# Two residual LoRA layers with per-batch adapters, using float32r high/low splits

A Trainium2 kernel in raw Bass, and a series of changes to it. Each change is traced through the code, then its result is given.

For each of 8 batches the kernel adds a rank-16 adapter product to x, giving y, and then adds a 2048x2048 linear layer with bias and a second rank-16 adapter of y. The sync engine loads x groups, weights and adapter tables. The scalar engine copies most operands into a float32r high part, the vector engine subtracts to get the low part, and the tensor engine multiplies the parts into PSUM. While the 16 output steps of batch n run, the x splits, rank projections and y windows of batch n + 1 are interleaved with them, using two alternating sets of `act_hi` and `act_lo`. Order rests on counting semaphores: each producer raises a count and each consumer waits for a number computed from batch, chunk and window.

## The reference

~~~python
import numpy as np
import jax
import jax.numpy as jnp
def _softmax(x, axis=-1):
    return jax.nn.softmax(x, axis=axis)
def _gelu(x):
    return jax.nn.gelu(x, approximate=True)
def _silu(x):
    return jax.nn.silu(x)
def _sigmoid(x):
    return jax.nn.sigmoid(x)
def _layernorm(x, axis=-1, eps=1e-05):
    m = jnp.mean(x, axis=axis, keepdims=True)
    v = jnp.var(x, axis=axis, keepdims=True)
    return (x - m) / jnp.sqrt(v + eps)
def _scatter_add(tgt, idx, src, axis=0):
    return tgt.at[idx].add(src)
def _segment_sum(src, seg, n):
    return jax.ops.segment_sum(src, seg, n)
kernel_name = 'mk_cond_resid_d2_seqx_r2_60581c'
def setup_inputs(seed: int=0):
    np.random.seed(seed)
    _w = jnp.asarray
    def _rec_inputs():
        import jax
        import jax.numpy as jnp
        _rk = jax.random.key(seed)
        x = -7.109e-05 + 0.9999 * jax.random.normal(jax.random.fold_in(_rk, 1), (8, 512, 2048), jnp.float32)
        _lenS = 512 - jax.random.randint(jax.random.fold_in(_rk, 7), (8,), 0, max(1, 512 // 4) + 1, jnp.int32)
        _lenS2 = 512 - jax.random.randint(jax.random.fold_in(_rk, 8), (8,), 0, max(1, 512 // 4) + 1, jnp.int32)
        itok_B_4_50 = jax.random.randint(jax.random.fold_in(_rk, 11), (8,), 4, 51, jnp.int32)
        itok_B_0_23 = jax.random.randint(jax.random.fold_in(_rk, 12), (8,), 0, 24, jnp.int32)
        return (x, itok_B_4_50, itok_B_0_23)
    x, itok_B_4_50, itok_B_0_23 = _rec_inputs()
    def _L0_cond_setup():
        import jax, jax.numpy as jnp
        import numpy as np
        RANK = 16
        ALPHA = 16.0
        SCALING = ALPHA / RANK
        key = jax.random.key(seed)
        k1, k2, k3, k4 = jax.random.split(key, 4)
        batch, n_tok, d_in, d_out, n_adapters, rank = (8, 1024, 2048, 2048, 64, RANK)
        x = jax.random.normal(k1, (batch, n_tok, d_in), dtype=jnp.float32)
        A = jax.random.normal(k2, (n_adapters, d_out, rank), dtype=jnp.float32) * 0.02
        B = jax.random.normal(k3, (n_adapters, rank, d_in), dtype=jnp.float32)
        adapter_ids = jax.random.randint(k4, (batch,), 0, n_adapters, dtype=jnp.int32)
        return {'x': x, 'A': A, 'B': B, 'adapter_ids': adapter_ids}
    _L0_cond_all = _L0_cond_setup()
    _L0_cond_in = {k: v for k, v in _L0_cond_all.items() if k in ('A', 'B')}
    del _L0_cond_all
    def _L1_cond_setup():
        import jax, jax.numpy as jnp
        import numpy as np
        R = 16
        ALPHA = 32
        SCALING = ALPHA / R
        SLOTS = 32
        IN_F = 2048
        OUT_F = 2048
        B, T = (8, 512)
        key = jax.random.key(seed)
        k1, k2, k3, k4, k5, k6 = jax.random.split(key, 6)
        x = jax.random.normal(k1, (B, T, IN_F), dtype=jnp.float32)
        adapter_mapping = jax.random.randint(k2, (B,), 0, SLOTS, dtype=jnp.int32)
        W = jax.random.normal(k3, (OUT_F, IN_F), dtype=jnp.float32) * 0.02
        b = jax.random.normal(k4, (OUT_F,), dtype=jnp.float32) * 0.02
        lora_As = jax.random.normal(k5, (SLOTS, IN_F, R), dtype=jnp.float32) * 0.02
        lora_Bs = jax.random.normal(k6, (SLOTS, R, OUT_F), dtype=jnp.float32) * 0.02
        return {'x': x, 'adapter_mapping': adapter_mapping, 'W': W, 'b': b, 'lora_As': lora_As, 'lora_Bs': lora_Bs}
    _L1_cond_all = _L1_cond_setup()
    _L1_cond_in = {k: v for k, v in _L1_cond_all.items() if k in ('W', 'b', 'lora_As', 'lora_Bs')}
    del _L1_cond_all
    return {'x': x, 'itok_B_4_50': itok_B_4_50, 'itok_B_0_23': itok_B_0_23, 'L0_cond_A': _L0_cond_in['A'], 'L0_cond_B': _L0_cond_in['B'], 'L1_cond_W': _L1_cond_in['W'], 'L1_cond_b': _L1_cond_in['b'], 'L1_cond_lora_As': _L1_cond_in['lora_As'], 'L1_cond_lora_Bs': _L1_cond_in['lora_Bs']}
def reference(x, itok_B_4_50, itok_B_0_23, L0_cond_A, L0_cond_B, L1_cond_W, L1_cond_b, L1_cond_lora_As, L1_cond_lora_Bs):
    import jax
    import jax.numpy as jnp
    def _L0_cond_ref(x, A, B, adapter_ids):
        import jax, jax.numpy as jnp
        import numpy as np
        RANK = 16
        ALPHA = 16.0
        SCALING = ALPHA / RANK
        B_req = B[adapter_ids]
        A_req = A[adapter_ids]
        Bx = jnp.einsum('bni,bri->bnr', x, B_req)
        out = jnp.einsum('bnr,bor->bno', Bx, A_req)
        return out * SCALING
    def _L1_cond_ref(x, adapter_mapping, W, b, lora_As, lora_Bs):
        import jax, jax.numpy as jnp
        import numpy as np
        R = 16
        ALPHA = 32
        SCALING = ALPHA / R
        SLOTS = 32
        IN_F = 2048
        OUT_F = 2048
        B, T = (8, 512)
        base_out = jnp.einsum('bti,oi->bto', x, W) + b
        A = lora_As[adapter_mapping]
        Bm = lora_Bs[adapter_mapping]
        lora_h = jnp.einsum('bti,bir->btr', x, A)
        lora_out = jnp.einsum('btr,bro->bto', lora_h, Bm)
        return base_out + lora_out * SCALING
    x = x + _L0_cond_ref(x, L0_cond_A, L0_cond_B, itok_B_4_50)
    x = x + _L1_cond_ref(x, itok_B_0_23, L1_cond_W, L1_cond_b, L1_cond_lora_As, L1_cond_lora_Bs)
    return x
_drawn_inputs = setup_inputs
def setup_inputs(seed=0):
    import zlib
    import numpy as np
    out = dict(_drawn_inputs(seed))
    spreads = {}
    factors = {'L1_cond_b': 8.0}
    for name, (base, spread) in spreads.items():
        noise = np.random.default_rng([zlib.crc32(name.encode()), seed]).standard_normal(out[name].shape)
        drawn = base * np.exp(spread * noise) if base else spread * noise
        out[name] = jnp.asarray(drawn.astype(out[name].dtype))
    for name, factor in factors.items():
        out[name] = (out[name] * factor).astype(out[name].dtype)
    return out
~~~

## The kernel

This version passes the check below.

~~~python
from contextlib import ExitStack
import concourse.bass as bass
from concourse import mybir
F32 = mybir.dt.float32
F32R = mybir.dt.float32r
I32 = mybir.dt.int32
ALU = mybir.AluOpType
ACT = mybir.ActivationFunctionType
P = 128
NB = 8
T = 512
D = 2048
C = D // P
R = 16
REP = P // R
Q = 4
QC = C // Q
SCALE1 = 32.0 / R
XG = 2
XSLOTS = 4
DMA = 16
X_PAIRS = 2
Y_PAIR = 3
PAIRS = C // 2
WINDOWS = C // 2
GROUPS = [slice(32 * g, 32 * (g + 1)) for g in range(4)]
HALVES = [slice(0, P // 2), slice(P // 2, P)]
def build(nc, x, ids0, ids1, a0, a0_down, b0, w, bias, a1, b1, eye, copies_of, out):
    with ExitStack() as ctx:
        def sb(name, shape, dt):
            return ctx.enter_context(nc.sbuf_tensor(name, shape, dt))
        def bank(name):
            return ctx.enter_context(nc.psum_tensor(name, [P, T], F32))
        def sem(name):
            return ctx.enter_context(nc.semaphore(name))
        act_hi = [sb(f"act_hi{i}", [P, C, T], F32R) for i in range(2)]
        act_lo = [sb(f"act_lo{i}", [P, C, T], F32R) for i in range(2)]
        x_stage = sb("x_stage", [P, XSLOTS, XG, T], F32)
        y_sum = sb("y_sum", [P, 2, T], F32)
        w_raw = [sb(f"w_raw{i}", [P, C + 1, P], F32) for i in range(2)]
        w_hi = sb("w_hi", [P, C + 1, P], F32R)
        w_lo = sb("w_lo", [P, C, P], F32R)
        b0_raw = sb("b0_raw", [P, C, R], F32)
        a1_raw = sb("a1_raw", [P, C, R], F32)
        a0_raw = sb("a0_raw", [P, C, R], F32)
        down = sb("down", [P, C, 4, 2, R], F32R)
        cross = sb("cross", [P, 4, 2, R], F32R)
        cross_small = sb("cross_small", [R, R], F32)
        copier = sb("copier", [R, P], F32)
        up0_raw = sb("up0_raw", [P, D], F32)
        up0 = sb("up0", [P, 2, 2, P], F32R)
        identity_raw = y_sum[:, 0, 0:P]
        identity = sb("identity", [P, P], F32R)
        rank0 = sb("rank0", [P, T], F32R)
        rank1 = [sb(f"rank1_{i}", [P, T], F32R) for i in range(2)]
        out_stage = [sb(f"out_stage{i}", [P, T], F32) for i in range(2)]
        bias_sb = sb("bias_sb", [P, C], F32)
        ids_sb = sb("ids_sb", [1, 2, NB], I32)
        acc = [bank(f"acc{i}") for i in range(2)]
        up_ps = [bank(f"up_ps{i}") for i in range(4)]
        down_ps = bank("down_ps")
        cross_ps = bank("cross_ps")
        ids_loaded = sem("ids_loaded")
        bias_loaded = sem("bias_loaded")
        identity_loaded = sem("identity_loaded")
        w_loaded = [sem(f"w_loaded{i}") for i in range(2)]
        x_loaded = [sem(f"x_loaded{i}") for i in range(XSLOTS)]
        x_rest_loaded = [sem(f"x_rest_loaded{i}") for i in range(XSLOTS)]
        b0_loaded = sem("b0_loaded")
        a1_loaded = sem("a1_loaded")
        a0_loaded = sem("a0_loaded")
        up0_loaded = sem("up0_loaded")
        w_hi_ready = sem("w_hi_ready")
        w_ready = sem("w_ready")
        quarter_done = sem("quarter_done")
        out_part = sem("out_part")
        out_ready = sem("out_ready")
        out_stored = [sem(f"out_stored{i}") for i in range(2)]
        x_hi_ready = sem("x_hi_ready")
        x_ready = sem("x_ready")
        down_hi_ready = sem("down_hi_ready")
        down_ready = sem("down_ready")
        down_done = sem("down_done")
        cross_done = sem("cross_done")
        cross_read = sem("cross_read")
        copies_done = sem("copies_done")
        copier_loaded = sem("copier_loaded")
        cross_hi_ready = sem("cross_hi_ready")
        cross_ready = sem("cross_ready")
        cross_zeroed = sem("cross_zeroed")
        rank1_done = sem("rank1_done")
        rank0_hi_ready = sem("rank0_hi_ready")
        rank0_ready = sem("rank0_ready")
        rank1_hi_ready = sem("rank1_hi_ready")
        rank1_ready = sem("rank1_ready")
        up0_hi_ready = sem("up0_hi_ready")
        up0_ready = sem("up0_ready")
        up0_done = sem("up0_done")
        y_part = sem("y_part")
        y_sum_ready = sem("y_sum_ready")
        y_hi_ready = sem("y_hi_ready")
        y_ready = sem("y_ready")
        block = ctx.enter_context(nc.Block())
        def first_x_stage(g):
            if g < XSLOTS:
                return x_stage[:, g], x_loaded[g]
            g -= XSLOTS
            half = w_raw[g // 2][:, 0:C, :].rearrange("p (g i k) f -> p g i (k f)", g=2, i=XG)
            return half[:, g % 2], x_rest_loaded[g]
        def f32(ap):
            return ap.bitcast(F32)
        def batches(eng, batch):
            with eng.Fori(0, NB // 2 - 1) as i:
                batch(2 * i, 0, True)
                batch(2 * i + 1, 1, True)
            batch(NB - 2, 0, True)
            batch(NB - 1, 1, False)
        @block.sync
        def _(sp):
            def load_w(n, o, s, k, first=False):
                if not first:
                    sp.wait_ge(w_ready, Q * (2 * k + s - 1))
                sp.dma_start(w_raw[s][:, 0:C, :],
                             w[bass.ds(o, 1)].rearrange("u p c f -> (u p) c f")).then_inc(w_loaded[s], DMA)
                a = sp.value_load(ids_sb[0:1, 1, bass.ds(n, 1)], min_val=0, max_val=b1.shape[0] - 1)
                sp.dma_start(
                    w_raw[s][:, C, :],
                    b1[bass.ds(a, 1), bass.ds(o, 1)].rearrange("u v r f -> (u v) r f")
                    .broadcast_to([REP, R, P])).then_inc(w_loaded[s], DMA)
            def load_x(m, g, first=False):
                if not first:
                    sp.wait_ge(x_ready, C * m + XG * (g - XSLOTS + 1))
                dst, loaded = first_x_stage(g) if first else (x_stage[:, g % XSLOTS], x_loaded[g % XSLOTS])
                sp.dma_start(dst, x[bass.ds(m, 1), :, XG * g:XG * (g + 1)]
                             .rearrange("u p c t -> (u p) c t")).then_inc(loaded, DMA)
            def store(n, j, s):
                t = C * n + 2 * j + s
                sp.wait_ge(out_ready, t + 1)
                sp.dma_start(out[bass.ds(t, 1)].rearrange("u p t -> (u p) t"),
                             out_stage[s][:, :]).then_inc(out_stored[s], DMA)
            def adapter(layer, m, table):
                a = sp.value_load(ids_sb[0:1, layer, bass.ds(m, 1)], min_val=0, max_val=table.shape[0] - 1)
                return table[bass.ds(a, 1)]
            def load_down(m, first=False):
                source = adapter(0, m, b0)
                if not first:
                    sp.wait_ge(down_ready, m)
                sp.dma_start(b0_raw[:, :, :], source.rearrange("u p c r -> (u p) c r")).then_inc(b0_loaded, DMA)
                source = adapter(1, m, a1)
                if not first:
                    sp.wait_ge(cross_done, m)
                sp.dma_start(a1_raw[:, :, :], source.rearrange("u p c r -> (u p) c r")).then_inc(a1_loaded, DMA)
                source = adapter(0, m, a0_down)
                sp.dma_start(a0_raw[:, :, :], source.rearrange("u p c r -> (u p) c r")).then_inc(a0_loaded, DMA)
            def load_up0(m, first=False):
                source = adapter(0, m, a0)
                if not first:
                    sp.wait_ge(up0_ready, WINDOWS * m)
                sp.dma_start(up0_raw[:, :], source.broadcast_to([REP, R, D]))\
                  .then_inc(up0_loaded, DMA)
            sp.dma_start(ids_sb[:, 0, :], ids0).then_inc(ids_loaded, DMA)
            sp.dma_start(ids_sb[:, 1, :], ids1).then_inc(ids_loaded, DMA)
            for g in range(2):
                load_x(0, g, first=True)
            sp.wait_ge(ids_loaded, 2 * DMA)
            load_down(0, first=True)
            for g in range(2, C // XG):
                load_x(0, g, first=True)
            load_up0(0, first=True)
            sp.dma_start(identity_raw, eye).then_inc(identity_loaded, DMA)
            sp.dma_start(copier[:, :], copies_of).then_inc(copier_loaded, DMA)
            sp.wait_ge(x_ready, 3 * C // 4)
            load_w(0, 0, 0, 0, first=True)
            sp.wait_ge(x_ready, C)
            load_w(0, 1, 1, 0, first=True)
            sp.dma_start(bias_sb[:, :], bias).then_inc(bias_loaded, DMA)
            for g in range(2):
                load_x(1, g)
            load_down(1)
            load_up0(1)
            def batch(n, par, ahead):
                m = n + 1
                def pair(j, x_groups=((), ()), fresh=False):
                    for s in range(2):
                        if not fresh:
                            load_w(n, 2 * (j + 1) + s, s, PAIRS * n + j + 1)
                        elif ahead:
                            load_w(m, s, s, PAIRS * m)
                        for g in x_groups[s]:
                            load_x(m, g)
                        store(n, j, s)
                if ahead:
                    pair(0, ((2, 3), (4, 5)))
                    pair(1, ((6, 7), ()))
                    with sp.Fori(2, PAIRS - 1) as j:
                        pair(j)
                else:
                    with sp.Fori(0, PAIRS - 1) as j:
                        pair(j)
                more = not isinstance(n, int)
                if more:
                    load_down(n + 2)
                    load_up0(n + 2)
                pair(PAIRS - 1, fresh=True)
                if more:
                    for g in range(2):
                        load_x(n + 2, g)
            for s in range(2):
                sp.sem_inc(out_stored[s], DMA)
            batches(sp, batch)
            for s in range(2):
                sp.wait_ge(out_stored[s], DMA * (NB * PAIRS + 1))
        @block.tensor
        def _(pe):
            def multiply_quarter(s, q, par):
                for c in range(QC * q, QC * (q + 1)):
                    pe.matmul(acc[s][:, :], w_hi[:, c, :], act_hi[par][:, c, :], start=(c == 0), stop=False)
                    pe.matmul(acc[s][:, :], w_hi[:, c, :], act_lo[par][:, c, :], start=False, stop=False)
                    mm = pe.matmul(acc[s][:, :], w_lo[:, c, :], act_hi[par][:, c, :],
                                   start=False, stop=(c == C - 1))
                mm.then_inc(quarter_done, 1)
            def step(n, o, s, par, between={}):
                t = C * n + o
                pe.wait_ge(out_part, t + 1)
                for q in range(Q):
                    pe.wait_ge(w_ready, Q * t + q + 1)
                    if q == Q - 1:
                        pe.wait_ge(rank1_ready, n + 1)
                        pe.matmul(acc[s][:, :], w_hi[:, C, :], rank1[par][:, :], start=False, stop=False)
                    multiply_quarter(s, q, par)
                    if q in between:
                        between[q]()
            def down_project(m, par):
                pe.wait_ge(down_ready, m + 1)
                for c in range(C):
                    if c % QC == 0:
                        pe.wait_ge(x_ready, C * m + c + QC)
                    weights = down[:, c, :, :, :].rearrange("p g h r -> p (g h r)")
                    pe.matmul(down_ps[:, :], weights, act_hi[par][:, c, :], start=(c == 0), stop=False)
                    mm = pe.matmul(down_ps[:, :], weights, act_lo[par][:, c, :], start=False, stop=(c == C - 1))
                mm.then_inc(down_done, 1)
                pe.wait_ge(a0_loaded, DMA * (m + 1))
                pe.wait_ge(a1_loaded, DMA * (m + 1))
                for c in range(C):
                    mm = pe.matmul(cross_ps[0:R, 0:R], a0_raw[:, c, :], a1_raw[:, c, :],
                                   start=(c == 0), stop=(c == C - 1))
                mm.then_inc(cross_done, 1)
            def copy_cross(m):
                pe.wait_ge(cross_read, m + 1)
                pe.matmul(cross_ps[:, 0:R], copier[:, :], cross_small[:, :], start=True, stop=True)\
                  .then_inc(copies_done, 1)
            def add_cross(m):
                pe.wait_ge(rank0_ready, m + 1)
                pe.wait_ge(cross_ready, m + 1)
                pe.matmul(down_ps[:, :], cross[:, :, :, :].rearrange("p g h r -> p (g h r)"), rank0[:, :],
                          start=False, stop=True, skip_group_check=True).then_inc(rank1_done, 1)
            def up_project(m, i, s):
                k = 2 * i + s
                pe.wait_ge(rank0_ready, m + 1)
                pe.wait_ge(up0_ready, WINDOWS * m + k + 1)
                pe.wait_ge(y_part, C * m + 2 * (k - 1))
                for u in range(2):
                    pe.matmul(up_ps[2 * s + u][:, :], up0[:, s, u, :], rank0[:, :], start=True, stop=True)\
                      .then_inc(up0_done, 1)
            def first_up_project(k):
                pe.wait_ge(rank0_ready, 1)
                pe.wait_ge(up0_ready, k + 1)
                if k >= 2:
                    pe.wait_ge(y_ready, 2 * (k - 1))
                for u in range(2):
                    ps = up_ps[2 * (k % 2) + u]
                    pe.matmul(ps[:, :], up0[:, k % 2, u, :], rank0[:, :], start=True, stop=False)
                    pe.matmul(ps[:, :], identity[:, :], act_lo[0][:, 2 * k + u, :], start=False, stop=False)
                    pe.matmul(ps[:, :], identity[:, :], act_hi[0][:, 2 * k + u, :], start=False, stop=True)\
                      .then_inc(up0_done, 1)
            down_project(0, 0)
            first_up_project(0)
            pe.wait_ge(copier_loaded, DMA)
            copy_cross(0)
            first_up_project(1)
            add_cross(0)
            for q in range(Q):
                if q < Q - 1:
                    first_up_project(2 * q + 2)
                    first_up_project(2 * q + 3)
                pe.wait_ge(w_ready, q + 1)
                pe.wait_ge(y_ready, QC * (q + 1))
                if q == Q - 1:
                    pe.wait_ge(rank1_ready, 1)
                    pe.matmul(acc[0][:, :], w_hi[:, C, :], rank1[0][:, :], start=False, stop=False)
                multiply_quarter(0, q, 0)
            def batch(n, par, ahead, started=False):
                m = n + 1
                def pair(j, window=None):
                    for s in range(2):
                        up = {} if window is None else {1: lambda: up_project(m, window, s)}
                        step(n, 2 * j + s, s, par, up)
                if not ahead:
                    with pe.Fori(0, PAIRS) as j:
                        pair(j)
                    return
                if started:
                    step(n, 1, 1, par)
                    pair(1)
                else:
                    with pe.Fori(0, X_PAIRS) as j:
                        pair(j)
                step(n, 4, 0, par)
                down_project(m, 1 - par)
                step(n, 5, 1, par, {0: lambda: copy_cross(m), 1: lambda: add_cross(m)})
                with pe.Fori(0, PAIRS // 2) as i:
                    pair(Y_PAIR + i, window=i)
                pair(PAIRS - 1)
            batch(0, 0, True, started=True)
            batch(1, 1, True)
            with pe.Fori(1, NB // 2 - 1) as i:
                batch(2 * i, 0, True)
                batch(2 * i + 1, 1, True)
            batch(NB - 2, 0, True)
            batch(NB - 1, 1, False)
        @block.scalar
        def _(act):
            def split_w(q, s, k):
                if q == 0:
                    act.wait_ge(w_loaded[s], 2 * DMA * (k + 1))
                end = QC * (q + 1) + (q == Q - 1)
                act.activation(w_hi[:, QC * q:end, :], w_raw[s][:, QC * q:end, :], ACT.Copy)\
                   .then_inc(w_hi_ready, 1)
            def step(n, j, s, auxiliary=(), last=False):
                o = 2 * j + s
                t = C * n + o
                for q in range(Q):
                    if q < len(auxiliary) and auxiliary[q]:
                        auxiliary[q]()
                    if not last:
                        act.wait_ge(quarter_done, Q * t + q + 1)
                        split_w(q, 1 - s, PAIRS * n + j + s)
            def split_down(m, first=False):
                act.wait_ge(b0_loaded, DMA * (m + 1))
                act.wait_ge(a1_loaded, DMA * (m + 1))
                if not first:
                    act.wait_ge(down_done, m)
                for g in range(4):
                    ins = act.activation(down[:, :, g, 0, :], (b0_raw, a1_raw)[g // 2][:, :, :], ACT.Copy)
                ins.then_inc(down_hi_ready, 1)
            def split_x(c, source, loaded, k, par):
                act.wait_ge(loaded, DMA * (k + 1))
                act.activation(act_hi[par][:, bass.ds(c, 1), :].rearrange("p u t -> p (u t)"),
                               source, ACT.Copy).then_inc(x_hi_ready, 1)
            def split_rank0(m):
                act.wait_ge(down_done, m + 1)
                for rows in HALVES:
                    ins = act.activation(rank0[rows, :], down_ps[HALVES[0], :], ACT.Copy)
                ins.then_inc(rank0_hi_ready, 1)
            def read_cross(m):
                act.wait_ge(cross_done, m + 1)
                act.activation(cross_small[:, :], cross_ps[0:R, 0:R], ACT.Copy).then_inc(cross_read, 1)
            def split_cross(m, first=False):
                if first:
                    act.wait_ge(cross_zeroed, 1)
                act.wait_ge(copies_done, m + 1)
                act.activation(cross[:, 2:4, 0, :], cross_ps[:, 0:R].unsqueeze(1).broadcast_to([P, 2, R]),
                               ACT.Copy).then_inc(cross_hi_ready, 1)
            def split_rank1(m, par):
                act.wait_ge(rank1_done, m + 1)
                for rows in HALVES:
                    ins = act.activation(rank1[par][rows, :], down_ps[HALVES[1], :], ACT.Copy, scale=SCALE1)
                ins.then_inc(rank1_hi_ready, 1)
            def split_up0(m, i, s, first=False):
                k = 2 * i + s
                act.wait_ge(up0_loaded, DMA * (m + 1))
                if not first:
                    act.wait_ge(up0_done, C * m + 2 * (k - 1))
                act.activation(up0[:, s, :, :].rearrange("p c f -> p (c f)"),
                               up0_raw[:, bass.ds(2 * P * k, 2 * P)], ACT.Copy).then_inc(up0_hi_ready, 1)
            def split_y(m, i, s, par):
                for u in range(2):
                    c = 4 * i + 2 * s + u
                    act.wait_ge(y_sum_ready, C * (m - 1) + c + 1)
                    act.activation(act_hi[par][:, bass.ds(c, 1), :].rearrange("p u t -> p (u t)"),
                                   y_sum[:, u, :], ACT.Copy).then_inc(y_hi_ready, 1)
            def first_split_y(k):
                for c in range(2 * k, 2 * k + 2):
                    act.wait_ge(up0_done, c + 1)
                    act.activation(act_hi[0][:, c, :], up_ps[c % 4][:, :], ACT.Copy).then_inc(y_hi_ready, 1)
            def first_split_x(cs):
                for c in cs:
                    source, loaded = first_x_stage(c // XG)
                    split_x(c, source[:, c % XG, :], loaded, 0, 0)
            first_split_x(range(QC))
            split_down(0, first=True)
            first_split_x(range(QC, C))
            split_rank0(0)
            read_cross(0)
            act.wait_ge(identity_loaded, DMA)
            act.activation(identity[:, :], identity_raw, ACT.Copy)
            split_up0(0, 0, 0, first=True)
            split_up0(0, 0, 1, first=True)
            split_cross(0, first=True)
            split_w(0, 0, 0)
            for k in range(WINDOWS):
                first_split_y(k)
                if k + 2 < WINDOWS:
                    split_up0(0, (k + 2) // 2, k % 2)
                if k == 1:
                    split_rank1(0, 0)
                if k % 2 and k // 2 + 1 < Q:
                    split_w(k // 2 + 1, 0, 0)
            def batch(n, par, ahead):
                m, new = n + 1, 1 - par
                loads = C // XG // XSLOTS
                def pair(j, aux=None, last=False):
                    work = aux or (lambda s: ())
                    step(n, j, 0, work(0))
                    step(n, j, 1, work(1), last)
                def x_work(j):
                    def of_step(s):
                        return [(lambda i=i: split_x(8 * j + 4 * s + i,
                                                     x_stage[:, 2 * s + i // XG, i % XG, :],
                                                     x_loaded[2 * s + i // XG], loads * m + j - 1, new))
                                for i in range(4)]
                    return of_step
                def y_work(i):
                    def of_step(s):
                        return [lambda: split_up0(m, i, s), None, None, lambda: split_y(m, i, s, new)]
                    return of_step
                if not ahead:
                    with act.Fori(0, PAIRS - 1) as j:
                        pair(j)
                    pair(PAIRS - 1, last=True)
                    return
                split_down(m)
                with act.Fori(0, X_PAIRS) as j:
                    pair(j, x_work(j))
                step(n, 2, 0)
                split_rank0(m)
                read_cross(m)
                step(n, 2, 1, (None, lambda: split_cross(m), None, lambda: split_rank1(m, new)))
                with act.Fori(0, PAIRS // 2) as i:
                    pair(Y_PAIR + i, y_work(i))
                pair(PAIRS - 1)
            batches(act, batch)
        @block.vector
        def _(dve):
            def split_w(t, q, s):
                dve.wait_ge(w_hi_ready, Q * t + q + 1)
                if q == Q - 1:
                    lo = w_hi[HALVES[1], C, :]
                    dve.tensor_tensor(lo, w_raw[s][HALVES[1], C, :], f32(lo), ALU.subtract)
                cs = slice(QC * q, QC * (q + 1))
                dve.tensor_tensor(w_lo[:, cs, :], w_raw[s][:, cs, :], f32(w_hi[:, cs, :]), ALU.subtract)\
                   .then_inc(w_ready, 1)
            def half(tile, par, c):
                return tile[par][:, bass.ds(c, 1), :].rearrange("p u t -> p (u t)")
            def finish(n, j, s, par):
                o = 2 * j + s
                t = C * n + o
                dve.wait_ge(quarter_done, Q * (t + 1))
                dve.wait_ge(out_stored[s], DMA * (PAIRS * n + j + 1))
                dve.scalar_tensor_tensor(out=out_stage[s][:, :], in0=acc[s][:, :],
                                         scalar=bias_sb[:, bass.ds(o, 1)], in1=f32(half(act_hi, par, o)),
                                         op0=ALU.add, op1=ALU.add).then_inc(out_part, 1)
                dve.wait_ge(out_part, t + 3)
                dve.tensor_tensor(out_stage[s][:, :], out_stage[s][:, :], f32(half(act_lo, par, o)), ALU.add)\
                   .then_inc(out_ready, 1)
            def step(n, j, s, par, auxiliary=(), last=False):
                t = C * n + 2 * j + s
                for q in range(Q):
                    if q < len(auxiliary) and auxiliary[q]:
                        auxiliary[q]()
                    if not last:
                        split_w(t + 1, q, 1 - s)
                finish(n, j, s, par)
            def split_down(m):
                dve.wait_ge(down_hi_ready, m + 1)
                for g in range(4):
                    ins = dve.tensor_tensor(down[:, :, g, 1, :], (b0_raw, a1_raw)[g // 2][:, :, :],
                                            f32(down[:, :, g, 0, :]), ALU.subtract)
                ins.then_inc(down_ready, 1)
            def split_x(m, c, source, par):
                dve.wait_ge(x_hi_ready, C * m + c + 1)
                dve.tensor_tensor(half(act_lo, par, c), source, f32(half(act_hi, par, c)), ALU.subtract)\
                   .then_inc(x_ready, 1)
            def split_rank0(m):
                dve.wait_ge(rank0_hi_ready, m + 1)
                for g in (1, 3):
                    ins = dve.tensor_tensor(rank0[GROUPS[g], :], down_ps[GROUPS[1], :],
                                            f32(rank0[GROUPS[g], :]), ALU.subtract)
                ins.then_inc(rank0_ready, 1)
            def split_cross(m):
                dve.wait_ge(cross_hi_ready, m + 1)
                lo = cross[HALVES[1], 2:4, 0, :]
                dve.tensor_tensor(lo, cross_ps[HALVES[1], 0:R].unsqueeze(1).broadcast_to([P // 2, 2, R]),
                                  f32(lo), ALU.subtract).then_inc(cross_ready, 1)
            def split_rank1(m, par):
                dve.wait_ge(rank1_hi_ready, m + 1)
                for g in (1, 3):
                    lo = rank1[par][GROUPS[g], :]
                    ins = dve.scalar_tensor_tensor(out=lo, in0=down_ps[GROUPS[3], :], scalar=SCALE1,
                                                   in1=f32(lo), op0=ALU.mult, op1=ALU.subtract)
                ins.then_inc(rank1_ready, 1)
            def split_up0(m, i, s):
                k = 2 * i + s
                dve.wait_ge(up0_hi_ready, WINDOWS * m + k + 1)
                lo = up0[HALVES[1], s, :, :].rearrange("p c f -> p (c f)")
                dve.tensor_tensor(lo, up0_raw[HALVES[1], bass.ds(2 * P * k, 2 * P)], f32(lo), ALU.subtract)\
                   .then_inc(up0_ready, 1)
            def sum_y(m, i, s, par):
                for u in range(2):
                    c = 4 * i + 2 * s + u
                    dve.wait_ge(up0_done, C * m + c + 1)
                    dve.tensor_tensor(y_sum[:, u, :], up_ps[2 * s + u][:, :], f32(half(act_hi, par, c)),
                                      ALU.add).then_inc(y_part, 1)
                for u in range(2):
                    c = 4 * i + 2 * s + u
                    dve.wait_ge(y_part, C * m + c + 1)
                    dve.tensor_tensor(y_sum[:, u, :], y_sum[:, u, :], f32(half(act_lo, par, c)),
                                      ALU.add).then_inc(y_sum_ready, 1)
            def split_y(m, i, s, par):
                for u in range(2):
                    c = 4 * i + 2 * s + u
                    dve.wait_ge(y_hi_ready, C * m + c + 1)
                    dve.tensor_tensor(half(act_lo, par, c), y_sum[:, u, :], f32(half(act_hi, par, c)),
                                      ALU.subtract).then_inc(y_ready, 1)
            def first_split_y(k):
                for c in range(2 * k, 2 * k + 2):
                    dve.wait_ge(y_hi_ready, c + 1)
                    dve.tensor_tensor(act_lo[0][:, c, :], up_ps[c % 4][:, :], f32(act_hi[0][:, c, :]),
                                      ALU.subtract).then_inc(y_ready, 1)
            def first_split_x(cs):
                for c in cs:
                    split_x(0, c, first_x_stage(c // XG)[0][:, c % XG, :], 0)
            dve.sem_inc(out_part, 2)
            dve.sem_inc(y_part, C)
            dve.memset(f32(cross[:, :, :, :]), 0.0).then_inc(cross_zeroed, 1)
            first_split_x(range(QC))
            split_down(0)
            first_split_x(range(QC, C))
            split_rank0(0)
            split_up0(0, 0, 0)
            split_up0(0, 0, 1)
            split_cross(0)
            split_w(0, 0, 0)
            for k in range(WINDOWS):
                first_split_y(k)
                if k + 2 < WINDOWS:
                    split_up0(0, (k + 2) // 2, k % 2)
                if k == 1:
                    split_rank1(0, 0)
                if k % 2 and k // 2 + 1 < Q:
                    split_w(0, k // 2 + 1, 0)
            dve.wait_ge(bias_loaded, DMA)
            def batch(n, par, ahead):
                m, new = n + 1, 1 - par
                def pair(j, aux=None, last=False):
                    work = aux or (lambda s: ())
                    step(n, j, 0, par, work(0))
                    step(n, j, 1, par, work(1), last)
                def x_work(j):
                    return lambda s: [(lambda i=i: split_x(m, 8 * j + 4 * s + i,
                                                           x_stage[:, 2 * s + i // XG, i % XG, :], new))
                                      for i in range(4)]
                def y_work(i):
                    def of_step(s):
                        return [lambda: split_up0(m, i, s), None, lambda: sum_y(m, i, s, new),
                                lambda: split_y(m, i, s, new)]
                    return of_step
                if not ahead:
                    with dve.Fori(0, PAIRS - 1) as j:
                        pair(j)
                    pair(PAIRS - 1, last=True)
                    return
                split_down(m)
                with dve.Fori(0, X_PAIRS) as j:
                    pair(j, x_work(j))
                step(n, 2, 0, par)
                split_rank0(m)
                step(n, 2, 1, par, (None, lambda: split_cross(m), None, lambda: split_rank1(m, new)))
                with dve.Fori(0, PAIRS // 2) as i:
                    pair(Y_PAIR + i, y_work(i))
                pair(PAIRS - 1)
            batches(dve, batch)
def kernel(x, itok_B_4_50, itok_B_0_23, L0_cond_A, L0_cond_B, L1_cond_W, L1_cond_b,
           L1_cond_lora_As, L1_cond_lora_Bs):
    import numpy as np
    import concourse.bacc as bacc
    from concourse.bass_utils import run_bass_kernel_spmd
    def laid(a, shape, order):
        return np.ascontiguousarray(np.asarray(a).reshape(shape).transpose(order))
    n0, n1 = L0_cond_A.shape[0], L1_cond_lora_As.shape[0]
    arrays = {
        "x": laid(x, (NB, T, C, P), (0, 3, 2, 1)),
        "ids0": laid(itok_B_4_50, (1, NB), (0, 1)),
        "ids1": laid(itok_B_0_23, (1, NB), (0, 1)),
        "a0": laid(L0_cond_A, (n0, D, R), (0, 2, 1)),
        "a0_down": laid(L0_cond_A, (n0, C, P, R), (0, 2, 1, 3)),
        "b0": laid(L0_cond_B, (n0, R, C, P), (0, 3, 2, 1)),
        "w": laid(L1_cond_W, (C, P, C, P), (0, 3, 2, 1)),
        "bias": laid(L1_cond_b, (C, P), (1, 0)),
        "a1": laid(L1_cond_lora_As, (n1, C, P, R), (0, 2, 1, 3)),
        "b1": laid(L1_cond_lora_Bs, (n1, R, C, P), (0, 2, 1, 3)),
        "eye": np.eye(P, dtype=np.float32),
        "copies_of": np.tile(np.eye(R, dtype=np.float32), (1, REP)),
    }
    nc = bacc.Bacc("TRN2", target_bir_lowering=False, num_devices=1, dynamic_dma_scratch_size=1024)
    aps = [nc.dram_tensor(name, a.shape, mybir.dt.from_np(a.dtype), kind="ExternalInput").ap()
           for name, a in arrays.items()]
    out = nc.dram_tensor("out", (NB * C, P, T), F32, kind="ExternalOutput").ap()
    build(nc, *aps, out)
    got = run_bass_kernel_spmd(nc, [arrays], core_ids=[0]).results[0]["out"]
    return np.ascontiguousarray(got.reshape(NB, C, P, T).transpose(0, 3, 1, 2)).reshape(NB, T, D)
~~~

## The check

Each version is built for the chip and then run in the instruction-level simulator with its race detector on. The run must end, and the outputs must be finite and agree with the reference within bounds. A version can fail by a data race (a PSUM bank conflict among them), a semaphore race, a deadlock, NaN or inf, wrong values, a read of memory that it has not written, or a refusal by the build. The simulator fills memory that was never written with NaN and refuses most reads of bytes that still belong to an earlier tile.

## Change 1, to the kernel above

~~~diff
--- before.py
+++ after.py
@@ -160,11 +160,11 @@
                   .then_inc(up0_loaded, DMA)
             sp.dma_start(ids_sb[:, 0, :], ids0).then_inc(ids_loaded, DMA)
             sp.dma_start(ids_sb[:, 1, :], ids1).then_inc(ids_loaded, DMA)
-            for g in range(2):
+            for g in range(3):
                 load_x(0, g, first=True)
             sp.wait_ge(ids_loaded, 2 * DMA)
             load_down(0, first=True)
-            for g in range(2, C // XG):
+            for g in range(3, C // XG):
                 load_x(0, g, first=True)
             load_up0(0, first=True)
             sp.dma_start(identity_raw, eye).then_inc(identity_loaded, DMA)
@@ -174,7 +174,7 @@
             sp.wait_ge(x_ready, C)
             load_w(0, 1, 1, 0, first=True)
             sp.dma_start(bias_sb[:, :], bias).then_inc(bias_loaded, DMA)
-            for g in range(2):
+            for g in range(3):
                 load_x(1, g)
             load_down(1)
             load_up0(1)
@@ -203,7 +203,7 @@
                     load_up0(n + 2)
                 pair(PAIRS - 1, fresh=True)
                 if more:
-                    for g in range(2):
+                    for g in range(3):
                         load_x(n + 2, g)
             for s in range(2):
                 sp.sem_inc(out_stored[s], DMA)
~~~

The change moves x group 2 ahead of `load_down` for the first batch and also widens the two later prefetch loops, for `load_x(1, g)` and `load_x(n + 2, g)`, to three groups. Two things are to be checked: whether the prefetch loops and `pair(0, ((2, 3), (4, 5)))` together load each group once per batch, and whether the `x_loaded[2]` counts that `split_x` awaits match the loads into that slot.

Each prefetch loop now issues groups 0, 1 and 2 of the coming batch. `pair(0, ((2, 3), (4, 5)))` and `pair(1, ((6, 7), ()))` keep their lists, so batch 1 gets 0, 1, 2, 2, 3, 4, 5, 6, 7: nine loads for eight groups. Both loads of group 2 write `x_stage[:, 2]`. Each of these `load_x` calls itself waits only for `x_ready` at 16 + 2 * (2 - 3) = 14, and the sync engine has already passed `sp.wait_ge(x_ready, C)`. No sync-engine wait names `x_loaded[2]`. The Trainium skill's page "DMA: Bandwidth & Descriptors" says that two DMAs on one queue are not ordered in their writes without a wait on the first one's semaphore. The second write of the slot races with the first.

Batch 0 leaves `x_loaded[2]` at 16, and the two loads take it to 32 and 48. `split_x` awaits 32 for group 2 and 48 for group 6, so the repeat also stands in for group 6. That second fault comes later, since `pair(0)` precedes `pair(1)`. The repeated bytes are equal, so the repeat alone changes no value; the shifted count can.

Verdict: it fails with a data race.

Result: the version failed with a data race.

~~~text
RaceCondition: Single-core race (core 0)
WRITE(x_stage) without proper synchronization with prior op WRITE(x_stage) that updates x_loaded2 to 32, but this WRITE only waited on x_loaded2 >= 16. Both are SDMA packets (numbered per (queue, engine) ring, over the whole run, in the order their producers registered them): prior is packets on HWDGE queue of SP (qSPDynamicHW) engines 0,1,2,3,4,5,6,7,8,9,10,11,12,13,14,15 (#23 on engine 0); current is packets on HWDGE queue of SP (qSPDynamicHW) engines 0,1,2,3,4,5,6,7,8,9,10,11,12,13,14,15 (#30 on engine 0): same ring (engine 0), but no packet from #23 up to (not including) #30 carries DMB or [cut]
[cut]
~~~

## Change 2, to the kernel above

This one passes the check and is taken as given; a later change starts from it.

~~~diff
--- before.py
+++ after.py
@@ -155,7 +155,7 @@
             def load_up0(m, first=False):
                 source = adapter(0, m, a0)
                 if not first:
-                    sp.wait_ge(up0_ready, WINDOWS * m)
+                    sp.wait_ge(up0_ready, PAIRS * m)
                 sp.dma_start(up0_raw[:, :], source.broadcast_to([REP, R, D]))\
                   .then_inc(up0_loaded, DMA)
             sp.dma_start(ids_sb[:, 0, :], ids0).then_inc(ids_loaded, DMA)
~~~

## Change 3, to the kernel above

~~~diff
--- before.py
+++ after.py
@@ -164,7 +164,7 @@
                 load_x(0, g, first=True)
             sp.wait_ge(ids_loaded, 2 * DMA)
             load_down(0, first=True)
-            for g in range(2, C // XG):
+            for g in range(3, C // XG):
                 load_x(0, g, first=True)
             load_up0(0, first=True)
             sp.dma_start(identity_raw, eye).then_inc(identity_loaded, DMA)
~~~

The change starts the second loop of first-batch x loads, the one after `load_down(0, first=True)`, at group 3 instead of group 2. Two things are to be checked: whether the two loops together load every group that `first_split_x` reads exactly once, and whether `x_ready` can reach the counts that the sync engine awaits before its first `load_w` calls.

The first loop loads groups 0 and 1, and the second now loads groups 3 to 7. Group 2 of batch 0 is in neither. `first_split_x(range(QC, C))` on the scalar engine starts with c = 4, which is group 2, and waits for `x_loaded[2]` at 16. The next load that raises this semaphore is `load_x(m, 2)` inside `pair(0, ((2, 3), (4, 5)))`, with m = 1.

Groups 0 and 1 give chunks 0 to 3, so `x_hi_ready` and `x_ready` both reach 4. The scalar engine then stands at `x_loaded[2]` 16 with a count of 0. The vector engine finishes `split_down(0)` and waits for `x_hi_ready` at 5. The tensor engine runs four chunks of `down_project(0, 0)` and waits for `x_ready` at 8. The sync engine issues the loads ahead of its next wait and stops at `sp.wait_ge(x_ready, 3 * C // 4)`, which is 12 against 4. The load that would release the scalar engine lies behind that wait, and only the scalar engine's progress can lift `x_ready`. The circle is closed and no engine moves.

Verdict: it deadlocks.

Result: the version deadlocked.

~~~text
DeadlockException: Deadlock detected!
simulate(): machine quiescent with 64 timeline(s) still parked — deadlock:
  core 0 I-121: parked on SemWait { wait: SyncWait { sync_type: semaphore, id: 125, ant_name: Some("x_ready"), wait_mode: sem_ge_imm, wait_value: Some(12), wait_reg: None }, receive_overhead_ns: 0 }
  core 0 I-1408: parked on DeviceAcquire { device: Engine { engine: PE, component: WAIT_STAGE }, role: OTHER, parts: DeviceParts { mask: 65535, mode: 0 } }
  core 0 I-1408: parked on SemWait { wait: SyncWait { sync_type: semaphore, id: 125, ant_name: Some("x_ready"), wait_mode: sem_ge_imm, wait_value: Some(8), wait_reg: None }, receive_overhead_ns: 29 }
  core 0 I-1409: parked on DeviceAcquire { device: Engine { engine: PE, component: WAIT_STAGE }, role: OTHER, parts: DeviceParts { mask: 65535, mode: 0 } }
[cut]
~~~

## Change 4, on top of change 2

~~~diff
--- before.py
+++ after.py
@@ -160,7 +160,7 @@
                   .then_inc(up0_loaded, DMA)
             sp.dma_start(ids_sb[:, 0, :], ids0).then_inc(ids_loaded, DMA)
             sp.dma_start(ids_sb[:, 1, :], ids1).then_inc(ids_loaded, DMA)
-            for g in range(2):
+            for g in range(3):
                 load_x(0, g, first=True)
             sp.wait_ge(ids_loaded, 2 * DMA)
             load_down(0, first=True)
~~~

The change extends the first loop of first-batch x loads, the one before the wait on `ids_loaded`, from two groups to three. Two things are to be checked: whether the two first-batch loops write each x group into its staging slot exactly once, and whether each count of `x_loaded[2]` awaited by `split_x` stands for the data of the batch and group it reads.

The first loop issues groups 0, 1 and 2, and the second still runs over `range(2, C // XG)`, so it issues group 2 again. `first_x_stage(2)` returns `x_stage[:, 2]` and `x_loaded[2]` both times. With `first=True` neither load waits on `x_ready`. Between them stand only `sp.wait_ge(ids_loaded, 2 * DMA)` and `load_down(0, first=True)`, neither of which waits for `x_loaded[2]`. By the Trainium skill's page "DMA: Bandwidth & Descriptors" a shared queue does not order two writes; only the first one's completion semaphore does. The second write of slot 2 races with the first.

The repeat also shifts the counts. Batch 0 now takes `x_loaded[2]` to 32 instead of 16. `split_x` of batch 1 awaits 32 for group 2, since k = 2 * 1 + 0 - 1 = 1, so that wait can pass before `load_x(1, 2)` delivers anything. This second fault lies in a later batch, behind the race between the opening loads. The two writes carry equal bytes, so it is the shifted count that can give wrong values.

Verdict: it fails with a data race.

Result: the version failed with a data race.

~~~text
RaceCondition: Single-core race (core 0)
WRITE(x_stage) without proper synchronization with prior op WRITE(x_stage) that updates x_loaded2 to 16, but this WRITE only waited on x_loaded2 >= 0. Both are SDMA packets (numbered per (queue, engine) ring, over the whole run, in the order their producers registered them): prior is packets on HWDGE queue of SP (qSPDynamicHW) engines 0,1,2,3,4,5,6,7,8,9,10,11,12,13,14,15 (#4 on engine 0); current is packets on HWDGE queue of SP (qSPDynamicHW) engines 0,1,2,3,4,5,6,7,8,9,10,11,12,13,14,15 (#8 on engine 0): same ring (engine 0), but no packet from #4 up to (not including) #8 carries DMB or WB,  [cut]
[cut]
~~~

## Change 5, to the kernel above

~~~diff
--- before.py
+++ after.py
@@ -160,11 +160,11 @@
                   .then_inc(up0_loaded, DMA)
             sp.dma_start(ids_sb[:, 0, :], ids0).then_inc(ids_loaded, DMA)
             sp.dma_start(ids_sb[:, 1, :], ids1).then_inc(ids_loaded, DMA)
-            for g in range(2):
+            for g in range(3):
                 load_x(0, g, first=True)
             sp.wait_ge(ids_loaded, 2 * DMA)
             load_down(0, first=True)
-            for g in range(2, C // XG):
+            for g in range(3, C // XG):
                 load_x(0, g, first=True)
             load_up0(0, first=True)
             sp.dma_start(identity_raw, eye).then_inc(identity_loaded, DMA)
~~~

The change moves the first-batch load of x group 2 from the loop after `load_down(0, first=True)` to the loop before the wait on `ids_loaded`. Two things are to be checked: whether the two loops together load each group exactly once into the buffer `first_x_stage` names, and whether the new issue order leaves every sync-engine wait reachable, with the `x_loaded[2]` counts unchanged.

The first loop issues groups 0, 1 and 2, and the second issues 3 to 7, so the eight groups are each loaded once. `first_x_stage` sends 0 to 3 to the four slots of `x_stage`, 4 and 5 to the halves of `w_raw[0]`, and 6 and 7 to the halves of `w_raw[1]`. Each has its own semaphore in `x_loaded` or `x_rest_loaded`, and no two loads share a destination.

With `first=True` no load waits, so group 2 adds no wait before `sp.wait_ge(ids_loaded, 2 * DMA)`. The two id DMAs that raise this count are issued earlier and depend on no x data. All of the first x loads precede the waits for `x_ready` at 12 and 16, so `first_split_x` can run through its 16 chunks and lift the count to 16. `x_loaded[2]` still stands at 16 after batch 0. `load_x(1, 2)` in `pair(0, ((2, 3), (4, 5)))` takes it to 32, which is the number that `split_x` awaits for batch 1 with k = 1, and group 6 takes it to 48 for k = 2.

Verdict: it passes the check.

Result: the version passed the check.
